# A change to a kernel

A Trainium2 kernel in raw Bass. Each change is traced through the code before it is run; then its result is given, and at the end why.

## The inputs

From the reference program:

~~~python
kernel_name = 'mk_vit_tower_cls_d2_tok_img1024_r4_af2195'
~~~

The reference program's inputs, by name, type and shape:

~~~text
x: float32 [32, 3, 96, 96]
cls_tok: float32 [1, 1, 256]
L0_tok_W: float32 [768, 256]
L0_tok_b: float32 [256]
L0_attn_Wq: float32 [256, 256]
L0_attn_bq: float32 [256]
L0_attn_Wk: float32 [256, 256]
L0_attn_bk: float32 [256]
L0_attn_Wv: float32 [256, 256]
L0_attn_bv: float32 [256]
L0_attn_dist_emb: float32 [511, 16]
L0_attn_Wo: float32 [256, 256]
L0_attn_bo: float32 [256]
L0_attn_ln_gamma: float32 [256]
L0_attn_ln_beta: float32 [256]
L0_ffn_ln1_g: float32 [256]
L0_ffn_ln1_b: float32 [256]
L0_ffn_ln2_g: float32 [256]
L0_ffn_ln2_b: float32 [256]
L0_ffn_Wq: float32 [256, 256]
L0_ffn_bq: float32 [256]
L0_ffn_Wk: float32 [256, 256]
L0_ffn_bk: float32 [256]
L0_ffn_Wv: float32 [256, 256]
L0_ffn_bv: float32 [256]
L0_ffn_Wo: float32 [256, 256]
L0_ffn_bo: float32 [256]
L0_ffn_Wr: float32 [256, 8]
L0_ffn_br: float32 [8]
L0_ffn_e_w1: float32 [8, 256, 1024]
L0_ffn_e_b1: float32 [8, 1024]
L0_ffn_e_w2: float32 [8, 1024, 256]
L0_ffn_e_b2: float32 [8, 256]
L1_attn_Wq: float32 [256, 256]
L1_attn_bq: float32 [256]
L1_attn_Wk: float32 [256, 256]
L1_attn_bk: float32 [256]
L1_attn_Wv: float32 [256, 256]
L1_attn_bv: float32 [256]
L1_attn_Wo: float32 [256, 256]
L1_attn_bo: float32 [256]
L1_attn_m: float32 [16]
L1_ffn_qw: float32 [256, 256]
L1_ffn_qb: float32 [256]
L1_ffn_kw: float32 [256, 64]
L1_ffn_kb: float32 [64]
L1_ffn_vw: float32 [256, 64]
L1_ffn_vb: float32 [64]
L1_ffn_ow: float32 [256, 256]
L1_ffn_ob: float32 [256]
L1_ffn_gate_w: float32 [256, 8]
L1_ffn_w1: float32 [8, 256, 512]
L1_ffn_w2: float32 [8, 512, 256]
L1_ffn_norm1_w: float32 [256]
L1_ffn_norm2_w: float32 [256]
~~~

## The kernel

This version passes the check below. Parts that the changes do not touch are left out, as marked.

~~~python
from contextlib import ExitStack
import numpy as np
import concourse.bass as bass
from concourse import mybir
F32 = mybir.dt.float32
I32, U32 = mybir.dt.int32, mybir.dt.uint32
ALU = mybir.AluOpType
ACT = mybir.ActivationFunctionType
AX = mybir.AxisListType
IMAGES, PER = 32, 3
GROUPS = -(-IMAGES // PER)
PATCH, SIDE = 16, 6
SEQ = SIDE * SIDE + 1
TOK = PER * SEQ
E, HEADS, HD = 256, 16, 16
CT = E // 128
HC = HEADS // CT
PK = 3 * PATCH * PATCH // 128
K0, K1 = (SEQ + 1) // 2, SEQ // 2
HS = SEQ * HEADS
# ... lines 21 to 24 left out
EXPERTS = 8
F0, F1 = 1024, 512
CAPACITY = int(1.25 * IMAGES * SEQ * 2 / EXPERTS)
LAST_REAL = (IMAGES - (GROUPS - 1) * PER) * SEQ
# ... lines 29 to 34 stand in the diff
MASKED = -1e30
ROWS = ["a_bo", "a_g", "a_b", "f_bo", "l_bq", "l_bk", "l_bv", "l_bo", "g_ob", "g_n1", "g_n2"]
COLS = ["a_bq", "a_bk", "a_bv", "f_g1", "f_b1", "f_g2", "f_b2", "f_bq", "f_bk", "f_bv",
# ... lines 38 to 40 left out
def build_tower(nc, A):
    ctx = ExitStack()
    with ctx:
        def sb(name, shape, dtype=F32):
            return ctx.enter_context(nc.sbuf_tensor("sb_" + name, shape, dtype))
        def sem(name):
            return ctx.enter_context(nc.semaphore(name))
        bank = [ctx.enter_context(nc.psum_tensor(f"bank{i}", [128, 512], F32)) for i in range(8)]
        ident = sb("ident", [128, 128])
        head_of_row = sb("head_of_row", [128, HC])
        third_of_head = sb("third_of_head", [TOK, HEADS])
        causal = sb("causal", [TOK, SEQ])
        of_image = sb("of_image", [TOK, PER])
        same_head = sb("same_head", [128, 128])
# ... lines 55 to 67 stand in the diff
        wtok = sb("wtok", [128, PK, E])
        base = sb("base", [TOK, E])
        relq = sb("relq", [128, REL, HC])
        relk = sb("relk", [128, REL, HC])
# ... lines 72 to 79 stand in the diff
        def col(name, c):
# ... lines 81 to 87 stand in the diff
        GATE = sb("GATE", [TOK, GROUPS, EXPERTS])
        slot = sb("slot", [TOK, EXPERTS, GROUPS], U32)
        entry = sb("entry", [TOK, EXPERTS, GROUPS, 2])
        plan_f = sb("plan_f", [1, 2, 3, EXPERTS + 1])
        plan = sb("plan", [1, 2, 3, EXPERTS + 1], I32)
# ... lines 93 to 106 stand in the diff
        SUM_dram = nc.dram_tensor("SUM_dram", [GROUPS * TOK + TILE, E], F32, kind="Internal").ap()
        LIST_dram = [nc.dram_tensor(f"LIST_dram{i}", [EXPERTS * SLOTS[i], 2], F32, kind="Internal").ap()
                     for i in range(2)]
        rel_scratch = {n: nc.dram_tensor("scratch_" + n, [2, TOK, REL * HEADS], F32, kind="Internal").ap()
                       for n in ("q", "k")}
        def of_group(t, g, width=E):
            return t[:, bass.ds(g * width, width)]
        DVE_LINKS = {"rel": 10, "causal": 7, "gqa": 8}
        POOL_LINKS = {"rel": 2, "causal": 2, "gqa": 2}
        def attention(tag, banks, same_buffers=None):
# ... lines 117 to 122 left out
            for n, shape in dict(
                    xin=[TOK, E], h0=[TOK, E], res=[TOK, E], hold=[TOK, E], work=[TOK, E], work2=[TOK, E],
                    xT=[128, CT, TOK], qT=[128, CT, TOK], kT=[128, CT, TOK], qM=[128, CT, PER, TOK],
                    kB=[128, CT, TOK, HC], vB=[TOK, PER, E], sc=[TOK, HS], pr=[TOK, HS],
# ... lines 127 to 131 left out
            for n in ("x3", "xin", "xT_psum", "xT", "qk_psum", "v_psum", "qT", "kT", "qM", "kB", "vB", "s_psum",
                      "shifted", "exped", "probs", "pT_psum", "pT", "c_psum", "cx", "cT_psum", "cT", "o_psum",
                      "stat", "rstd", "stat2", "rstd2", "in2", "bias_in", "done", "dve", "pool"):
                L["s_" + n] = sem(f"{tag}_{n}")
            return L
        a1 = attention("rel", bank[0:4])
# ... lines 138 to 143 stand in the diff
        nT = sb("nT", [128, CT, TOK])
        gT = sb("gT", [128, CT, TOK])
        ln = dict(b=bank[0:4])
        kb_flat = a1["kB"][:].rearrange("p c t h -> p (c t h)")
# ... lines 148 to 154 left out
        for n in ("stat", "rstd", "xin", "xT_psum", "xT", "qkv_psum", "qkv", "squares", "norm2", "norm", "qn",
                  "km", "qT_psum", "qT", "kv_psum", "kv", "cT_psum", "cT", "o_psum", "bias_in", "done", "dve",
                  "pool"):
            ln["s_" + n] = sem("cos_" + n)
        LN_LINKS = 2
        s_const = sem("s_const")
        s_patch = sem("s_patch")
        s_tok = sem("s_tok")
        s_qe_psum = sem("s_qe_psum")
        s_qe = sem("s_qe")
        s_qe_out = [sem(f"s_qe_out{i}") for i in range(2)]
        s_rel_in = sem("s_rel_in")
        s_relsum = sem("s_relsum")
        s_nT_psum = sem("s_nT_psum")
        s_nT = sem("s_nT")
        s_log = sem("s_log")
        s_lg = sem("s_lg")
        s_scale = sem("s_scale")
        s_scale2 = sem("s_scale2")
        s_gT_psum = sem("s_gT_psum")
        s_gT = sem("s_gT")
        s_glog = sem("s_glog")
        s_glg = sem("s_glg")
# ... lines 178 to 184 stand in the diff
        s_tie_listed = sem("s_tie_listed")
# ... lines 186 to 192 stand in the diff
        s_shifted0 = sem("s_shifted0")
        s_y_sum = sem("s_y_sum")
        s_links = sem("s_links")
        RING = 4
# ... lines 197 to 201 left out
        s_fin_stat = sem("s_fin_stat")
        s_fin_rstd = sem("s_fin_rstd")
        s_fin = sem("s_fin")
        s_out = sem("s_out")
        s_fin_pool = sem("s_fin_pool")
        fin = dict(st=sb("fin_st", [TOK, GROUPS, 6]), mv=sb("fin_mv", [TOK, GROUPS, 2]),
                              va=sb("fin_va", [TOK, GROUPS]), rs=sb("fin_rs", [TOK, GROUPS]))
        loads = [(ident, A["c_ident"]), (head_of_row, A["c_head_of_row"]), (third_of_head, A["c_third"]),
# ... lines 210 to 216 stand in the diff
        carriers = [0]
        def idle_element():
            carriers[0] += 1
            return idle[0:1, carriers[0] - 1:carriers[0]]
        def carry_dve():
            nc.vector.memset(idle_element(), 0.0)
        def carry_pool():
# ... lines 224 to 265 stand in the diff
                    .then_inc(s_weights[b], 16)
                eng.dma_start(b_dn[b][:], A["eb2"][bass.ds(e, 1)].rearrange("o n -> (o n)").partition_broadcast(TILE))\
                    .then_inc(s_weights[b], 16)
        @block.sync
        def _(sp):
            for dst, src in loads:
                sp.dma_start(dst[:], src[:]).then_inc(s_const, 16)
            sp.dma_start(rows[:].rearrange("p r e -> p (r e)"),
                         A["rows"].rearrange("r e -> (r e)").partition_broadcast(TOK)).then_inc(s_const, 16)
            sp.dma_start(br0[:], A["br0"].partition_broadcast(TOK)).then_inc(s_const, 16)
            def send_relative(n):
                for i, way in enumerate(("q", "k")):
                    sp.wait_ge(s_qe, 6 * n + 3 * i + 3)
                    dst = rel_scratch[way][0]
                    sp.dma_start(dst, qe[:, i, :]).then_inc(s_qe_out[i], 16)
                for i, way in enumerate(("q", "k")):
                    sp.wait_ge(s_qe_out[i], 16 * (n + 1))
                    src = rel_scratch[way]
                    wide = REL * HEADS
                    for j in range(PER):
# ... lines 286 to 290 left out
                        dst = relb[j * SEQ:(j + 1) * SEQ, i, :]
                        if way == "k":
                            dst = dst.rearrange("p (r h) -> p r h", h=HEADS)
                        sp.dma_start(dst, bass.AP(tensor=src.tensor, offset=at, ap=ap)).then_inc(s_rel_in, 16)
            def relative_block(n, last=False):
                if not last:
                    sp.wait_ge(s_tok, n + 1)
                    at = bass.ds(n + 1, 1)
                    sp.dma_start(patches, A["xT"][at].rearrange("o p k t -> p (o k) t")).then_inc(s_patch, 16)
# ... lines 300 to 305 stand in the diff
            relative_block(GROUPS - 1, last=True)
            def lists(M):
                i_ = M["i"]
                sp.wait_ge(M["s_plan"], 1)
                sp.wait_ge(M["s_listed"], 16 * 2 * GROUPS)
                if M is m0:
                    more = sp.value_load(ties[0:1, 0:1], min_val=0, max_val=EXPERTS * IMAGES * SEQ)
# ... lines 313 to 336 stand in the diff
            def groups_of(t, lo, hi):
                return t[:, lo * E:hi * E].rearrange("t (g e) -> t g e", e=E)
            lists(m0)
# ... lines 340 to 345 stand in the diff
            sp.dma_start(A["out"], H[:]).then_inc(s_out, 16)
            sp.wait_ge(s_out, 16)
        @block.tensor
        def _(pe):
            def transpose_in(L, n):
# ... lines 351 to 354 left out
                last.then_inc(L["s_xT_psum"], 1)
# ... lines 356 to 364 left out
            def project_values(L, n, p):
                pe.wait_ge(L["s_x3"], L["at"] + n + 1)
                for j in range(PER):
                    dst = (L["b"][0][0:TOK, j * E:(j + 1) * E] if j < 2 else L["b"][3][0:TOK, 0:E])
# ... lines 369 to 371 left out
            def scores(L, n):
                pe.wait_ge(L["s_kB"], L["at"] + n + 1)
                pe.wait_ge(L["s_qM"], L["at"] + n + 1)
                for b, (lo, hi) in enumerate(((0, K0), (K0, SEQ))):
                    dst = L["b"][1 + b][0:TOK, 0:(hi - lo) * HEADS].rearrange("p (k h) -> p k h", h=HEADS)
                    for j in range(PER):
                        for c in range(CT):
                            last = nc.tensor.matmul(dst[:, :, c * HC:(c + 1) * HC], L["qM"][:, c, j, :],
                                                    L["kB"][:, c, j * SEQ + lo:j * SEQ + hi, :],
                                                    start=(j == 0 and c == 0), stop=(j == PER - 1 and c == CT - 1),
                                                    skip_group_check=True)
                last.then_inc(L["s_s_psum"], 1)
            def transpose_probs(L, n):
                pe.wait_ge(L["s_probs"], L["at"] + n + 1)
                for t in range(CHUNKS):
                    w = min(HPC * SEQ, HS - t * HPC * SEQ)
                    dst = L["b"][0 if t < 3 else 3][0:w, (t % 3) * TOK:(t % 3 + 1) * TOK]
                    last = nc.tensor.transpose(dst, L["pr"][:, t * HPC * SEQ:t * HPC * SEQ + w], ident[0:TOK, 0:TOK])
                last.then_inc(L["s_pT_psum"], 1)
            def contexts(L, n):
                pe.wait_ge(L["s_pT"], L["at"] + n + 1)
                for j in range(PER):
                    dst = L["b"][1][0:SEQ, j * E:(j + 1) * E] if j < 2 else L["b"][2][0:SEQ, 0:E]
# ... lines 395 to 425 left out
            def distances(n):
                pe.wait_ge(a1["s_qT"], n + 1)
                pe.wait_ge(a1["s_kT"], n + 1)
                for i, (x, table) in enumerate(((a1["qT"], relq), (a1["kT"], relk))):
                    for part in range(3):
# ... lines 431 to 434 left out
                        dst = a1["b"][1 + u % 2][0:TOK, 0:(hi - lo) * HEADS]
                        dst = dst.rearrange("p (r h) -> p r h", h=HEADS)
# ... lines 437 to 502 left out
            def rank(M):
# ... lines 504 to 506 left out
                nc.tensor.matmul(bank[0][0:TOK, 0:n], before[:, :], tmp8[1][:].rearrange(flat), start=True, stop=False)
                nc.tensor.matmul(bank[0][0:TOK, 0:n], ones[:, :], tmp8[2][:].rearrange(flat), start=False, stop=True)
                nc.tensor.matmul(bank[0][0:TOK, n:n + EXPERTS], ones[:, :], tmp8[1][:, GROUPS - 1, :], start=True, stop=False)
                nc.tensor.matmul(bank[0][0:TOK, n:n + EXPERTS], ones[:, :], tmp8[2][:, GROUPS - 1, :], start=False, stop=True)\
                    .then_inc(M["s_rank_psum"], 1)
            def experts(M):
                nf, width = M["nf"], M["width"]
# ... lines 514 to 553 stand in the diff
                if not first:
                    pe.wait_ge(ln["s_done"], n)
                pe.wait_ge(ln["s_xin"], n + 1)
                for c in range(CT):
                    last = nc.tensor.transpose(ln["b"][0][:, c * TOK:(c + 1) * TOK], ln["xin"][:, c * 128:(c + 1) * 128],
                                               ident[0:TOK, 0:TOK])
                last.then_inc(ln["s_xT_psum"], 1)
# ... lines 561 to 639 left out
        def _(act):
            def copy_scaled(L, n, p=None):
                act.wait_ge(L["s_xT_psum"], L["at"] + n + 1)
# ... lines 643 to 646 left out
                for c in range(CT):
                    last = nc.scalar.activation(L["xT"][:, c, :], L["b"][0][:, c * TOK:(c + 1) * TOK], ACT.Identity,
                                                bias=col(p + "_b1", c), scale=col(p + "_g1", c))
                last.then_inc(L["s_xT"], 1)
            def queries_keys(L, n, bq, bk):
                act.wait_ge(L["s_qk_psum"], L["at"] + n + 1)
                for src, dst, bias, s in ((L["b"][1], L["qT"], bq, L["s_qT"]), (L["b"][2], L["kT"], bk, L["s_kT"])):
                    for c in range(CT):
                        last = nc.scalar.activation(dst[:, c, :], src[:, c * TOK:(c + 1) * TOK], ACT.Identity,
                                                    bias=col(bias, c))
# ... lines 657 to 673 left out
            def ctx_T(L, n, bv):
                act.wait_ge(L["s_cT_psum"], L["at"] + n + 1)
                for c in range(CT):
                    last = nc.scalar.activation(L["cT"][:, c, :], L["b"][0][:, c * TOK:(c + 1) * TOK], ACT.Identity,
                                                bias=col(bv, c))
# ... lines 679 to 688 left out
            def normed_T(n, first=False):
                act.wait_ge(s_nT_psum, n + 1)
                for c in range(CT):
                    last = nc.scalar.activation(nT[:, c, :], a2["b"][0][:, c * TOK:(c + 1) * TOK], ACT.Identity,
                                                bias=col("f_b2", c), scale=col("f_g2", c))
                last.then_inc(s_nT, 1)
                act.wait_ge(a2["s_in2"], n + 1)
                act.dma_start(X_dram[bass.ds(n * TOK, TOK)], a2["work2"][:]).then_inc(s_rows, 16)
                act.wait_ge(a2["s_done"], n + 1)
                act.dma_start(SUM_dram[bass.ds(n * TOK, TOK)], of_group(H, n)).then_inc(s_rows, 16)
            act.dma_start(LIST_dram[0], A["c_list0"]).then_inc(s_init, 16)
            act.dma_start(LIST_dram[1], A["c_list1"]).then_inc(s_init, 16)
# ... lines 701 to 733 left out
            nc.scalar.activation(tmp8[1][:], tmp8[0][:], ACT.Exp).then_inc(m0["s_exp"], 1)
            def gelus(M, norm, bias):
# ... lines 736 to 746 stand in the diff
                                                    ACT.Identity if norm else ACT.Copy, **kw)
                    last.then_inc(M["s_x_T"], 1)
                    for f in range(nf):
                        act.wait_ge(M["s_up"], u * nf + f + 1)
# ... lines 751 to 765 stand in the diff
            gelus(m0, True, True)
            nc.scalar.activation(inv_scale[:, 0, :], cols[:, COLS.index("l_m"), :], ACT.Sigmoid)\
                .then_inc(s_scale, 1)
            act.wait_ge(s_scale, 1)
            nc.scalar.activation(inv_scale[:, 1, :], inv_scale[:, 0, :], ACT.Exp, scale=-float(np.log(SEQ)))\
                .then_inc(s_scale2, 1)
            def cos_1(n):
                act.wait_ge(ln["s_xT_psum"], n + 1)
# ... lines 774 to 786 left out
            def src_T(n):
# ... lines 788 to 791 left out
                act.dma_start(X_dram[bass.ds(n * TOK, TOK)], a3["work2"][:]).then_inc(s_rows, 16)
                act.dma_start(SUM_dram[bass.ds(n * TOK, TOK)], a3["work2"][:]).then_inc(s_rows, 16)
# ... lines 794 to 826 left out
            nc.scalar.activation(tmp8[0][:], LOGITS[:], ACT.Sigmoid).then_inc(m1["s_exp"], 1)
            gelus(m1, False, False)
        @block.vector
        def _(dve):
# ... lines 831 to 851 left out
            def causal_pre(n, first=False):
# ... lines 853 to 858 left out
                normed(a2["res"][:], of_group(H, n), a2["mv"][:, 0:1], a2["rs"][:, 0:1]).then_inc(a2["s_xin"], 1)
            def keys(L, n):
                dve.wait_ge(L["s_kT"], L["at"] + n + 1)
                k = L["kT"][:].rearrange("p c t -> p (c t)")
                nc.vector.tensor_tensor(
                    L["kB"][:].rearrange("p c t h -> p (c t) h"), k[:, :, None].to_broadcast([128, CT * TOK, HC]),
                    head_of_row[:, None, :].to_broadcast([128, CT * TOK, HC]), ALU.mult).then_inc(L["s_kB"], 1)
# ... lines 866 to 874 left out
            def shift(L, n, extra):
                dve.wait_ge(L["s_s_psum"], L["at"] + n + 1)
                for b, (lo, hi) in enumerate(((0, K0), (K0, SEQ))):
                    s = L["b"][1 + b][0:TOK, 0:(hi - lo) * HEADS].rearrange("p (k h) -> p k h", h=HEADS)
                    o = L["sc"][:, lo * HEADS:hi * HEADS].rearrange("p (k h) -> p k h", h=HEADS)
                    if extra == "rel":
                        ins = nc.vector.tensor_tensor(o, s, relb[:, 0, lo * HEADS:hi * HEADS]
                                                      .rearrange("p (k h) -> p k h", h=HEADS), ALU.add)
                    elif extra == "causal":
                        ins = nc.vector.tensor_tensor(o, s, causal[:, lo:hi, None].to_broadcast(
# ... lines 885 to 924 left out
            def logits_in(n, s_in, s_done_, src, bias):
                dve.wait_ge(s_in, n + 1)
                dst = LOGITS[:].rearrange("p g e -> p (g e)")[:, bass.ds(n * EXPERTS, EXPERTS)]
# ... lines 928 to 941 left out
            def gqa_post(n):
# ... lines 943 to 952 left out
                nc.vector.scalar_tensor_tensor(a3["work2"][:], a3["work"][:], a3["rs2"][:, 0:1], row("g_n1"),
                                               ALU.mult, ALU.mult).then_inc(a3["s_in2"], 1)
# ... lines 955 to 1010 left out
            dve.wait_ge(m0["s_exp"], 1)
# ... lines 1012 to 1023 left out
            def route(M):
                i_ = M["i"]
                def lk(ins):
                    mlink(ins)
                lk(nc.vector.tensor_scalar(chosen[:, GROUPS - 1, :], chosen[:, GROUPS - 1, :], real[:, 0:1], None, ALU.mult))
                lk(nc.vector.memset(prefix[:, 0, :], 0.0))
                for g in range(1, GROUPS):
                    ins = nc.vector.tensor_tensor(prefix[:, g, :], prefix[:, g - 1, :], chosen[:, g - 1, :], ALU.add)
# ... lines 1032 to 1047 left out
                for k in range(2):
                    ins = entries(lk, k)
                    if k == 0:
                        lk(ins)
                ins.then_inc(M["s_entries"], 1)
                whole = M["tiles"] - 1
                count = bank[0][0:1, n:n + EXPERTS]
                tiles, at, last = (plan_f[0:1, i_, j, :] for j in range(3))
# ... lines 1056 to 1063 stand in the diff
                lk(nc.vector.memset(at[:, 0:1], 0.0))
                if M is m0:
                    lk(nc.vector.tensor_reduce(ties_f[:], count, AX.X, ALU.add))
                    lk(nc.vector.tensor_scalar(ties[:], ties_f[:], -2.0 * IMAGES * SEQ, None, ALU.add))
                for e in range(EXPERTS):
                    lk(nc.vector.tensor_tensor(at[:, e + 1:e + 2], at[:, e:e + 1], tiles[:, e:e + 1], ALU.add))
                nc.vector.tensor_copy(plan[0:1, i_, :, :], plan_f[0:1, i_, :, :]).then_inc(M["s_plan"], 1)
                dve.wait_ge(M["s_plan"], 1)
                if M is m0:
# ... lines 1073 to 1078 left out
                    with dve.If(more > 0):
                        for k in range(2, EXPERTS):
                            ins = entries(tie_link, k)
                            if k < EXPERTS - 1:
                                tie_link(ins)
                        ins.then_inc(s_tie_entries, 1)
# ... lines 1085 to 1108 stand in the diff
            dve.wait_ge(s_back[1], 16)
            def cos_pre(n):
                nc.vector.bn_stats(ln["st"][:], of_group(H, n)).then_inc(ln["s_dve"], 1)
                dve.wait_ge(ln["s_dve"], n * LN_LINKS + 1)
                carry_dve()
                nc.vector.bn_aggr(ln["mv"][:], ln["st"][:]).then_inc(ln["s_stat"], 1)
                dve.wait_ge(ln["s_rstd"], n + 1)
                normed(ln["xin"][:], of_group(H, n), ln["mv"][:, 0:1], ln["rs"][:, 0:1]).then_inc(ln["s_xin"], 1)
# ... lines 1117 to 1144 left out
            def cos_post(n):
                dve.wait_ge(ln["s_o_psum"], n + 1)
                dve.wait_ge(ln["s_bias_in"], n + 1)
                nc.vector.tensor_tensor(of_group(H, n), ln["b"][0][0:TOK, 0:E], ln["hold"][:], ALU.add).then_inc(ln["s_done"], 1)
# ... lines 1149 to 1174 left out
            dve.sem_inc(s_glg, 1)
# ... lines 1176 to 1188 left out
            dve.wait_ge(m1["s_exp"], 1)
# ... lines 1190 to 1226 left out
        def _(pool):
# ... lines 1228 to 1256 left out
                    last = nc.gpsimd.tensor_copy(L["qM"][:, :, j, j * SEQ:(j + 1) * SEQ],
                                                 L["qT"][:, :, j * SEQ:(j + 1) * SEQ])
# ... lines 1259 to 1280 left out
            def add_rows(M):
                i_ = M["i"]
# ... lines 1283 to 1289 left out
                def wait_alone():
                    pool.sem_inc(s_idle, 1)
                pool.wait_ge(m0["s_added"], 16)
                pool.wait_ge(m1["s_added"], 16)
# ... lines 1294 to 1297 left out
                if M is m0:
                    more = pool.value_load(ties[0:1, 0:1], min_val=0, max_val=EXPERTS * IMAGES * SEQ)
                    with pool.If(more > 0):
                        pool.wait_ge(s_tie_entries, 1)
                        for k in range(2, EXPERTS):
                            list_tokens(k, s_tie_listed)
# ... lines 1304 to 1327 stand in the diff
            for i, value in enumerate((EPS, EPS_A, EPS_R)):
                nc.gpsimd.memset(eps[:, i:i + 1], value)
            nc.gpsimd.memset(ones[:], 1.0)
            nc.gpsimd.memset(a2["qM"][:], 0.0)
            nc.gpsimd.memset(a1["qM"][:], 0.0).then_inc(s_zeroed, 1)
# ... lines 1333 to 1374 left out
            def cos_bias(n, first=False):
                if not first:
                    pool.wait_ge(ln["s_done"], n)
                nc.gpsimd.tensor_tensor(ln["hold"][:], of_group(H, n), row("l_bo"), ALU.add).then_inc(ln["s_bias_in"], 1)
# ... lines 1379 to 1427 left out
def _layout(i):
# ... lines 1429 to 1435 left out
    base = np.empty((PER, SEQ, E), f)
# ... lines 1437 to 1439 left out
    a["wtok"] = _by_tile(i["L0_tok_W"])
# ... lines 1441 to 1459 left out
    last = emb.shape[0] // 2
# ... lines 1461 to 1473 left out
    p, t = np.arange(128), np.arange(TOK)
    a["c_ident"] = np.eye(128, dtype=f)
    a["c_head_of_row"] = (p[:, None] // HD == np.arange(HC)).astype(f)
    a["c_third"] = (t[:, None] // SEQ == np.arange(HEADS) % HPC).astype(f)
    a["c_causal"] = np.where(np.arange(SEQ) > t[:, None] % SEQ, f(MASKED), f(0))
    a["c_of_image"] = (t[:, None] // SEQ == np.arange(PER)).astype(f)
# ... lines 1480 to 1487 stand in the diff
    entry[..., 0] = t[:, None, None] + TOK * np.arange(GROUPS)
    a["c_entry"] = entry.view(f)
    for k, n in enumerate(SLOTS):
        empty = np.zeros((EXPERTS * n, 2), np.int32)
        empty[:, 0] = GROUPS * TOK + np.arange(EXPERTS * n) % TILE
# ... lines 1493 to 1496 left out
def kernel(**inputs):
# ... lines 1498 to 1501 left out
    A = {n: nc.dram_tensor("in_" + n, v.shape, mybir.dt.from_np(v.dtype), kind="ExternalInput").ap()
         for n, v in arrays.items()}
    A["out"] = nc.dram_tensor("out", (TOK, GROUPS * E), F32, kind="ExternalOutput").ap()
# ... lines 1505 to 1508 left out
~~~

## The check

Each version is built for the chip and then run in the instruction-level simulator with its race detector on. The run must end, and the outputs must be finite and agree with the reference within bounds. A version can fail by a data race, a semaphore race, a deadlock, NaN or inf, wrong values, a read of memory that it has not written, or a refusal by the build. The simulator fills memory that was never written with NaN and refuses most reads of bytes that still belong to an earlier tile.

## Change 1, to the kernel above

~~~diff
--- before.py
+++ after.py
@@ -29,6 +29,7 @@
 TILE = 128
 TILES = (-(-IMAGES * SEQ // TILE), -(-CAPACITY // TILE))
 AHEAD = 4
+BUFS = 3
 SLOTS = tuple(n * TILE for n in TILES)
 FAR = 2 ** 20
 EPS, EPS_A, EPS_R = 1e-5, 1e-12, 1e-6
@@ -55,13 +56,12 @@
         before = sb("before", [TOK, TOK])
         ones = sb("ones", [TOK, TOK])
         half = sb("half", [TOK, 1])
-        idle = sb("idle", [1, 128])
+        idle = sb("idle", [1, 160])
         eps = sb("eps", [TOK, 3])
         rev8 = sb("rev8", [TOK, EXPERTS])
         slot_base = sb("slot_base", [TOK, 2, EXPERTS])
         real = sb("real", [TOK, 1])
         fulls = sb("fulls", [1, TILES[0] - 1])
-        row_step = sb("row_step", [1, 2, EXPERTS])
         rows = sb("rows", [TOK, len(ROWS), E])
         cols = sb("cols", [128, len(COLS), CT])
         mats = sb("mats", [128, len(MATS), CT, E])
@@ -72,8 +72,8 @@
         wr0 = sb("wr0", [128, CT, EXPERTS])
         wr1 = sb("wr1", [128, CT, EXPERTS])
         br0 = sb("br0", [TOK, EXPERTS])
-        b_up = [sb(f"b_up{i}", [128, F0 // 128]) for i in range(2)]
-        b_dn = [sb(f"b_dn{i}", [TILE, E]) for i in range(2)]
+        b_up = [sb(f"b_up{i}", [128, F0 // 128]) for i in range(BUFS)]
+        b_dn = [sb(f"b_dn{i}", [TILE, E]) for i in range(BUFS)]
         inv_scale = sb("inv_scale", [128, 2, CT])
         def row(name):
             return rows[:, ROWS.index(name), :]
@@ -81,7 +81,8 @@
             return cols[:, COLS.index(name), c:c + 1]
         def mat(name, c, lo=0, hi=E):
             return mats[:, MATS.index(name), c, lo:hi]
-        H = sb("H", [TOK, GROUPS * E])
+        H_all = sb("H", [128, GROUPS * E])
+        H = H_all[0:TOK, :]
         SRC_all = sb("SRC", [128, GROUPS * E])
         SRC = SRC_all[0:TOK, :]
         LOGITS = sb("LOGITS", [TOK, GROUPS, EXPERTS])
@@ -93,14 +94,12 @@
         ties_f = sb("ties_f", [1, 1])
         ties = sb("ties", [1, 1], I32)
         over = sb("over", [1, EXPERTS, TILES[0] - 1])
-        in_list = sb("in_list", [TILE, 2])
-        out_list = sb("out_list", [TILE, 2])
-        x_rows = sb("x_rows", [TILE, E])
+        lists_in = [sb(f"list{i}", [TILE, TILES[0], 2]) for i in range(BUFS)]
+        out_row = sb("out_row", [TILE, 1])
         x_T = sb("x_T", [128, CT, TILE])
-        y_sum = sb("y_sum", [TILE, E])
-        y_rows = sb("y_rows", [TILE, E])
         w_up = [sb(f"w_up{i}", [128, CT * F0]) for i in range(2)]
         w_dn = [sb(f"w_dn{i}", [128, F0 // 128 * E]) for i in range(2)]
+        up3, dn3 = (H_all, SRC_all[:, F1 * CT:]), (SRC_all, SRC_all)
         mid_flat = sb("mid", [128, 2 * REL * HEADS + 2 * HS])
         mid = mid_flat[:, 0:F0 // 128 * TILE].rearrange("p (f t) -> p f t", t=TILE)
         X_dram = nc.dram_tensor("X_dram", [GROUPS * TOK + TILE, E], F32, kind="Internal").ap()
@@ -138,6 +137,10 @@
         a2 = attention("causal", bank[4:8])
         a3 = attention("gqa", bank[4:8], same_buffers=a2)
         s_zeroed = sem("s_zeroed")
+        rows_flat = a1["kB"][:].rearrange("p c t h -> p (c t h)")
+        x_rows = [[rows_flat[:, (2 * i + j) * E:(2 * i + j + 1) * E] for j in range(2)] for i in range(BUFS)]
+        y_flat = a1["qM"][:].rearrange("p c j t -> p (c j t)")
+        y_sum, y_rows = y_flat[:, 0:E], y_flat[:, E:2 * E]
         patches = SRC_all[:, 0:PK * TOK].rearrange("p (k t) -> p k t", t=TOK)
         qe = mid_flat[0:TOK, 0:2 * REL * HEADS].rearrange("p (i r) -> p i r", i=2)
         relb = mid_flat[0:TOK, 2 * REL * HEADS:2 * REL * HEADS + 2 * HS].rearrange("p (i r) -> p i r", i=2)
@@ -178,7 +181,7 @@
         s_rows = sem("s_rows")
         s_idle = sem("s_idle")
         s_init = sem("s_init")
-        s_weights = [sem(f"s_weights{i}") for i in range(2)]
+        s_weights = [sem(f"s_weights{i}") for i in range(BUFS)]
         s_back = [sem(f"s_back{i}") for i in range(2)]
         s_tie_links = sem("s_tie_links")
         s_tie_entries = sem("s_tie_entries")
@@ -186,7 +189,7 @@
         def mixture(i, width):
             M = dict(i=i, tag=f"moe{i}", width=width, nf=width // 128, tiles=TILES[i], slots=SLOTS[i])
             for n in ("exp", "chosen", "rank_psum", "plan", "entries", "listed", "up", "act",
-                      "in_list", "x_rows", "xT_psum", "x_T", "down", "out_list", "y", "added"):
+                      "list", "x_rows", "xT_psum", "x_T", "down", "y", "added"):
                 M["s_" + n] = sem(f"moe{i}_{n}")
             return M
         m0, m1 = mixture(0, F0), mixture(1, F1)
@@ -210,7 +213,7 @@
                  (causal, A["c_causal"]), (of_image, A["c_of_image"]), (same_head, A["c_same_head"]),
                  (before, A["c_before"]), (rev8, A["c_rev8"]),
                  (slot_base, A["c_slot_base"]), (real, A["c_real"]), (fulls, A["c_fulls"]),
-                 (row_step, A["c_row_step"]), (entry, A["c_entry"]), (base, A["base"]), (wtok, A["wtok"]),
+                 (entry, A["c_entry"]), (base, A["base"]), (wtok, A["wtok"]),
                  (cols, A["cols"]), (relq, A["relq"]), (relk, A["relk"]), (wr0, A["wr0"]), (wr1, A["wr1"]),
                  (mats, A["mats"])]
         N_LOADS = len(loads) + 2
@@ -224,42 +227,62 @@
             nc.gpsimd.tensor_tensor(idle_element(), half[0:1, :], half[0:1, :], ALU.add)
         def carry_pe(free):
             nc.tensor.matmul(free[0:1, 0:1], ident[:, 0:1], ident[:, 0:1], start=True, stop=True)
-        def walk(eng, M, tile, expert=None):
+        def walk(eng, M, tile, unroll=False):
             i_ = M["i"]
-            with eng.Fori(0, EXPERTS // 2) as i:
-                for b in range(2):
-                    e = 2 * i + b
-                    n = eng.value_load(plan[0:1, i_, 0, bass.ds(e, 1)], min_val=1, max_val=M["tiles"])
-                    at = eng.value_load(plan[0:1, i_, 1, bass.ds(e, 1)], min_val=0, max_val=M["tiles"] * EXPERTS)
-                    if expert:
-                        expert(i, b, e, at)
-                    tile(i, b, e, 0, at)
-                    for t in range(1, min(AHEAD, M["tiles"])):
-                        with eng.If(n > t):
-                            tile(i, b, e, t, at + t)
-                    if M["tiles"] > AHEAD:
-                        with eng.If(n > AHEAD):
-                            with eng.Fori(AHEAD, M["tiles"]) as t:
+            def expert(i, b):
+                e = BUFS * i + b
+                if b > 1:
+                    e = nc.s_assert_within(e, 0, EXPERTS - 1)
+                n = eng.value_load(plan[0:1, i_, 0, bass.ds(e, 1)], min_val=1, max_val=M["tiles"])
+                at = eng.value_load(plan[0:1, i_, 1, bass.ds(e, 1)], min_val=0, max_val=M["tiles"] * EXPERTS)
+                tile(i, b, e, 0, 0, at)
+                for t in range(1, min(AHEAD, M["tiles"])):
+                    with eng.If(n > t):
+                        tile(i, b, e, t, t % 2, at + t)
+                if M["tiles"] > AHEAD:
+                    with eng.If(n > AHEAD):
+                        if unroll:
+                            for t in range(AHEAD, M["tiles"]):
                                 with eng.If(n > t):
-                                    tile(i, b, e, t, at + t)
+                                    tile(i, b, e, t, t % 2, at + t)
+                        else:
+                            with eng.Fori(AHEAD, M["tiles"], 2) as t:
+                                for k in range(2):
+                                    with eng.If(n > t + k):
+                                        tile(i, b, e, t + k, k, at + (t + k))
                                 eng.nop()
-                            eng.nop()
+                        eng.nop()
+            with eng.Fori(0, -(-EXPERTS // BUFS)) as i:
+                for b in range(BUFS):
+                    if b < EXPERTS % BUFS:
+                        expert(i, b)
+                    else:
+                        with eng.If(i < EXPERTS // BUFS):
+                            expert(i, b)
+                eng.nop()
+        def is_first(t):
+            return isinstance(t, int) and t == 0
         def tiles_so_far(eng, M):
             return eng.value_load(plan[0:1, M["i"], 1, EXPERTS:EXPERTS + 1], min_val=EXPERTS,
                                   max_val=M["tiles"] * EXPERTS)
         def after_first(eng, i, b, t, what):
-            if b == 0 and isinstance(t, int) and t == 0:
+            if b == 0 and is_first(t):
                 with eng.If(i > 0):
                     what()
             else:
                 what()
         block = ctx.enter_context(nc.Block())
         LOADS = (4, 2)
-        def weights_there(M, i):
-            return 16 * (LOADS[0] * (i + 1) if M is m0 else LOADS[0] * EXPERTS // 2 + LOADS[1] * (i + 1))
+        def weights_there(M, i, b):
+            before_ = 0 if M is m0 else LOADS[0] * len(range(b, EXPERTS, BUFS))
+            return 16 * (before_ + LOADS[M["i"]] * (i + 1))
+        def up_of(M, b):
+            return w_up[b] if b < 2 else up3[M["i"]]
+        def down_of(M, b):
+            return w_dn[b] if b < 2 else dn3[M["i"]]
         def load_expert(eng, M, e, b):
             up, down = (A["e_w1"], A["e_w2"]) if M is m0 else (A["g_w1"], A["g_w2"])
-            for dst, src in ((w_up[b][:, 0:CT * M["width"]], up), (w_dn[b][:, 0:M["nf"] * E], down)):
+            for dst, src in ((up_of(M, b)[:, 0:CT * M["width"]], up), (down_of(M, b)[:, 0:M["nf"] * E], down)):
                 eng.dma_start(dst, src[bass.ds(e, 1)].rearrange("o p n -> p (o n)")).then_inc(s_weights[b], 16)
             if M is m0:
                 eng.dma_start(b_up[b][:], A["eb1"][bass.ds(e, 1)].rearrange("o p n -> p (o n)"))\
@@ -300,6 +323,7 @@
                 send_relative(n)
             sp.dma_start(patches, A["xT"][0]).then_inc(s_patch, 16)
             load_expert(sp, m0, 0, 0)
+            load_expert(sp, m0, 1, 1)
             relative_block(0)
             with sp.Fori(1, GROUPS - 1) as n:
                 relative_block(n)
@@ -313,24 +337,17 @@
                     with sp.If(more > 0):
                         sp.wait_ge(s_tie_listed, 16 * (EXPERTS - 2) * GROUPS)
                     sp.nop()
-                def out_of(u, slot_):
-                    sp.wait_ge(M["s_added"], 16 * u)
-                    sp.dma_start(out_list[:], LIST_dram[i_][bass.ds(slot_, TILE)]).then_inc(M["s_out_list"], 16)
-                def tile(i, b, e, t, u):
-                    sp.wait_ge(M["s_xT_psum"], u + 1)
-                    sp.dma_start(in_list[:], LIST_dram[i_][bass.ds(e * M["slots"] + t * TILE, TILE)])\
-                        .then_inc(M["s_in_list"], 16)
-                    def before_it():
-                        if isinstance(t, int) and t == 0:
-                            out_of(u, sp.value_load(plan[0:1, i_, 2, bass.ds(e, 1)], min_val=0,
-                                                    max_val=EXPERTS * M["slots"] - TILE))
-                        else:
-                            out_of(u, e * M["slots"] + (t - 1) * TILE)
-                    after_first(sp, i, b, t, before_it)
+                def tile(i, b, e, t, parity, u):
+                    if is_first(t):
+                        with sp.If(i > 0):
+                            at = sp.value_load(plan[0:1, i_, 1, bass.ds(nc.s_assert_within(e - 2, 1, EXPERTS - 1), 1)],
+                                               min_val=0, max_val=M["tiles"] * EXPERTS)
+                            sp.wait_ge(M["s_added"], 16 * (at + 1))
+                        sp.dma_start(lists_in[b][:, 0:M["tiles"], :],
+                                     LIST_dram[i_][bass.ds(e * M["slots"], M["slots"])]
+                                     .rearrange("(t p) w -> p t w", p=TILE)).then_inc(M["s_list"], 16)
                 walk(sp, M, tile)
                 u = tiles_so_far(sp, M)
-                out_of(u, sp.value_load(plan[0:1, i_, 2, EXPERTS:EXPERTS + 1], min_val=0,
-                                        max_val=EXPERTS * M["slots"] - TILE))
                 sp.wait_ge(M["s_added"], 16 * (u + 1))
             def sum_rows(lo, hi):
                 return SUM_dram[lo * TOK:hi * TOK].rearrange("(g t) e -> t g e", t=TOK)
@@ -340,6 +357,7 @@
             sp.dma_start(groups_of(H, 0, 1), sum_rows(0, 1)).then_inc(s_back[0], 16)
             sp.dma_start(groups_of(H, 1, GROUPS), sum_rows(1, GROUPS)).then_inc(s_back[1], 16)
             load_expert(sp, m1, 0, 0)
+            load_expert(sp, m1, 1, 1)
             lists(m1)
             sp.dma_start(groups_of(SRC, 0, GROUPS), sum_rows(0, GROUPS)).then_inc(s_back[0], 16)
             sp.wait_ge(s_fin, GROUPS)
@@ -514,40 +532,39 @@
                 pe.wait_ge(M["s_plan"], 1)
                 def down(u, f, b):
                     pe.wait_ge(M["s_act"], RING + u * nf + f + 1)
-                    return nc.tensor.matmul(bank[5][:, 0:E], mid[:, f, :], w_dn[b][:, f * E:(f + 1) * E],
+                    return nc.tensor.matmul(bank[5][:, 0:E], mid[:, f, :], down_of(M, b)[:, f * E:(f + 1) * E],
                                             start=(f == 0), stop=(f == nf - 1))
                 def tail(u, b):
                     down(u, nf - 2, b)
                     down(u, nf - 1, b).then_inc(M["s_down"], 1)
-                def tile(i, b, e, t, u):
+                def tile(i, b, e, t, parity, u):
                     pe.wait_ge(M["s_x_rows"], 16 * (u + 1))
                     carry_pe(bank[4])
                     pe.wait_ge(M["s_x_T"], u + 1)
                     carry_pe(bank[4])
                     for c in range(CT):
-                        last = nc.tensor.transpose(bank[4][:, c * TILE:(c + 1) * TILE], x_rows[:, c * 128:(c + 1) * 128],
-                                                   ident[:, :])
+                        last = nc.tensor.transpose(bank[4][:, c * TILE:(c + 1) * TILE],
+                                                   x_rows[b][parity][:, c * 128:(c + 1) * 128], ident[:, :])
                     last.then_inc(M["s_xT_psum"], 1)
-                    start = isinstance(t, int) and t == 0
-                    after_first(pe, i, b, t, lambda: tail(u - 1, 1 - b if start else b))
-                    if start:
-                        pe.wait_ge(s_weights[b], weights_there(M, i))
+                    after_first(pe, i, b, t, lambda: tail(u - 1, (b - 1) % BUFS if is_first(t) else b))
+                    if is_first(t):
+                        pe.wait_ge(s_weights[b], weights_there(M, i, b))
                     pe.wait_ge(M["s_x_T"], u + 2)
                     for f in range(nf):
                         pe.wait_ge(M["s_act"], RING + u * nf + f - 3)
                         for c in range(CT):
                             at = c * width + f * 128
-                            last = nc.tensor.matmul(bank[f % RING][:, 0:TILE], w_up[b][:, at:at + 128], x_T[:, c, :],
+                            last = nc.tensor.matmul(bank[f % RING][:, 0:TILE], up_of(M, b)[:, at:at + 128], x_T[:, c, :],
                                                     start=(c == 0), stop=(c == CT - 1))
                         last.then_inc(M["s_up"], 1)
                         if f == 2:
                             pe.wait_ge(M["s_y"], u + 1)
                         if f >= 2:
                             down(u, f - 2, b)
-                pe.sem_inc(M["s_xT_psum"], 1)
+                pe.sem_inc(M["s_xT_psum"], 2)
                 pe.sem_inc(M["s_down"], 1)
                 walk(pe, M, tile)
-                tail(tiles_so_far(pe, M) - 1, 1)
+                tail(tiles_so_far(pe, M) - 1, (EXPERTS - 1) % BUFS)
             rank(m0)
             experts(m0)
             def cos_block_1(n, first=False):
@@ -736,11 +753,10 @@
                 nf = M["nf"]
                 act.sem_inc(M["s_act"], RING)
                 act.wait_ge(M["s_plan"], 1)
-                def tile(i, b, e, t, u):
-                    start = isinstance(t, int) and t == 0
-                    if start and bias:
-                        act.wait_ge(s_weights[b], weights_there(M, i))
-                    act.wait_ge(M["s_xT_psum"], u + 2)
+                def tile(i, b, e, t, parity, u):
+                    if is_first(t) and bias:
+                        act.wait_ge(s_weights[b], weights_there(M, i, b))
+                    act.wait_ge(M["s_xT_psum"], u + 3)
                     for c in range(CT):
                         kw = dict(bias=col("f_b2", c), scale=col("f_g2", c)) if norm else {}
                         last = nc.scalar.activation(x_T[:, c, :], bank[4][:, c * TILE:(c + 1) * TILE],
@@ -751,15 +767,15 @@
                         kw = dict(bias=b_up[b][:, f:f + 1]) if bias else {}
                         nc.scalar.activation(mid[:, f, :], bank[f % RING][:, 0:TILE], ACT.Gelu, **kw)\
                             .then_inc(M["s_act"], 1)
-                        if f == 2 and start:
+                        if f == 2 and is_first(t):
                             def load_next():
                                 act.wait_ge(M["s_down"], u + 1)
                                 act.wait_ge(M["s_y"], u + 1)
-                                load_expert(act, M, nc.s_assert_within(e + 1, 1, EXPERTS - 1), 1 - b)
-                            if b == 0:
+                                load_expert(act, M, nc.s_assert_within(e + 2, 2, EXPERTS - 1), (b + 2) % BUFS)
+                            if b == BUFS - 1:
                                 load_next()
                             else:
-                                with act.If(i < EXPERTS // 2 - 1):
+                                with act.If(i < EXPERTS // BUFS):
                                     load_next()
                 act.sem_inc(M["s_x_T"], 1)
                 walk(act, M, tile)
@@ -1056,8 +1072,7 @@
                 lk(nc.vector.tensor_tensor(over[:, :, 0:whole], count[:, :, None].to_broadcast([1, EXPERTS, whole]),
                                            fulls[:, None, 0:whole].to_broadcast([1, EXPERTS, whole]), ALU.is_gt))
                 lk(nc.vector.tensor_reduce(tiles[:, 0:EXPERTS], over[:, :, 0:whole], AX.X, ALU.add))
-                lk(nc.vector.scalar_tensor_tensor(last[:, 1:EXPERTS + 1], tiles[:, 0:EXPERTS], float(TILE),
-                                                  row_step[:, i_, :], ALU.mult, ALU.add))
+                lk(nc.vector.tensor_copy(last[:, 1:EXPERTS + 1], tiles[:, 0:EXPERTS]))
                 lk(nc.vector.tensor_scalar(tiles[:, 0:EXPERTS], tiles[:, 0:EXPERTS], 1.0, None, ALU.add))
                 lk(nc.vector.memset(tiles[:, EXPERTS:EXPERTS + 1], 0.0))
                 lk(nc.vector.memset(last[:, 0:1], 0.0))
@@ -1085,24 +1100,36 @@
                         dve.wait_ge(s_tie_entries, 1)
                     dve.nop()
             def weigh(M, bias):
-                def out_of(u, b):
+                def out_of(u, b, t):
                     dve.wait_ge(M["s_down"], u + 1)
-                    dve.wait_ge(M["s_out_list"], 16 * u)
+                    carry_dve()
+                    dve.wait_ge(M["s_added"], 16 * u)
+                    carry_dve()
+                    entry_ = lists_in[b][:].rearrange("p t w -> p (t w)")
+                    nc.vector.tensor_copy(out_row[:].bitcast(U32), entry_[:, bass.ds(t * 2, 1)].bitcast(U32))
                     src = bank[5][:, 0:E]
                     if bias:
                         nc.vector.tensor_tensor(y_sum[:], src, b_dn[b][:], ALU.add).then_inc(s_y_sum, 1)
                         dve.wait_ge(s_y_sum, u)
                         src = y_sum[:]
-                    nc.vector.tensor_scalar(y_rows[:], src, out_list[:, 1:2], None, ALU.mult).then_inc(M["s_y"], 1)
-                def tile(i, b, e, t, u):
-                    start = isinstance(t, int) and t == 0
-                    after_first(dve, i, b, t, lambda: out_of(u, 1 - b if start else b))
-                    if start and bias:
-                        dve.wait_ge(s_weights[b], weights_there(M, i))
+                    nc.vector.tensor_scalar(y_rows[:], src, entry_[:, bass.ds(t * 2 + 1, 1)], None, ALU.mult)\
+                        .then_inc(M["s_y"], 1)
+                def last_of(e):
+                    return dve.value_load(plan[0:1, M["i"], 2, e:e + 1] if isinstance(e, int) else
+                                          plan[0:1, M["i"], 2, bass.ds(e, 1)], min_val=0, max_val=M["tiles"] - 1)
+                def tile(i, b, e, t, parity, u):
+                    if is_first(t):
+                        after_first(dve, i, b, t, lambda: out_of(u, (b - 1) % BUFS, last_of(e)))
+                        dve.wait_ge(M["s_list"], 16 * (BUFS * i + b + 1))
                         carry_dve()
+                        if bias:
+                            dve.wait_ge(s_weights[b], weights_there(M, i, b))
+                            carry_dve()
+                    else:
+                        out_of(u, b, t - 1)
                 dve.sem_inc(M["s_y"], 1)
                 walk(dve, M, tile)
-                out_of(tiles_so_far(dve, M), 1)
+                out_of(tiles_so_far(dve, M), (EXPERTS - 1) % BUFS, last_of(EXPERTS))
             route(m0)
             weigh(m0, True)
             dve.wait_ge(s_back[0], 16)
@@ -1304,24 +1331,31 @@
                     pool.nop()
                 pool.wait_ge(s_rows, 32 * GROUPS * (i_ + 1))
                 def out_of(u):
-                    pool.wait_ge(M["s_y"], u + 1)
+                    pool.wait_ge(M["s_y"], u)
                     wait_alone()
                     pool.indirect_dma_start(
-                        out=SUM_dram, out_offset=bass.IndirectOffsetOnAxis(ap=out_list[:, 0:1].bitcast(U32), axis=0),
+                        out=SUM_dram, out_offset=bass.IndirectOffsetOnAxis(ap=out_row[:, 0:1].bitcast(U32), axis=0),
                         in_=y_rows[:], in_offset=None, compute_op=ALU.add, bounds_check=GROUPS * TOK + TILE - 1,
                         oob_is_err=True).then_inc(M["s_added"], 16)
-                def tile(i, b, e, t, u):
-                    pool.wait_ge(M["s_in_list"], 16 * (u + 1))
-                    wait_alone()
+                def tile(i, b, e, t, parity, u):
+                    if is_first(t):
+                        pool.wait_ge(M["s_list"], 16 * (BUFS * i + b + 1))
+                        wait_alone()
                     pool.wait_ge(M["s_xT_psum"], u + 1)
                     wait_alone()
                     pool.indirect_dma_start(
-                        out=x_rows[:], out_offset=None, in_=X_dram,
-                        in_offset=bass.IndirectOffsetOnAxis(ap=in_list[:, 0:1].bitcast(U32), axis=0))\
+                        out=x_rows[b][parity][:], out_offset=None, in_=X_dram,
+                        in_offset=bass.IndirectOffsetOnAxis(ap=lists_in[b][:, t, 0:1].bitcast(U32), axis=0))\
                         .then_inc(M["s_x_rows"], 16)
-                    after_first(pool, i, b, t, lambda: out_of(u))
-                walk(pool, M, tile)
-                out_of(tiles_so_far(pool, M))
+                    if t < 2 and b < 2:
+                        with pool.If(u > 1):
+                            out_of(u)
+                    else:
+                        out_of(u)
+                walk(pool, M, tile, unroll=True)
+                u = tiles_so_far(pool, M)
+                out_of(u)
+                out_of(u + 1)
             pool.dma_start(X_dram[GROUPS * TOK:], A["c_spare"]).then_inc(m0["s_added"], 16)
             pool.dma_start(SUM_dram[GROUPS * TOK:], A["c_spare"]).then_inc(m1["s_added"], 16)
             nc.gpsimd.memset(half[:], -0.5)
@@ -1480,8 +1514,8 @@
     a["c_same_head"] = (p[:, None] // HD == p // HD).astype(f)
     a["c_before"] = (t[:, None] < t).astype(f)
     expert = np.arange(EXPERTS)
-    a["c_row_step"] = np.stack([expert * n for n in SLOTS]).astype(f)[None]
-    a["c_slot_base"] = np.broadcast_to(a["c_row_step"] - f(FAR), (TOK, 2, EXPERTS))
+    first_slot = np.stack([expert * n for n in SLOTS]).astype(f)
+    a["c_slot_base"] = np.broadcast_to(first_slot - f(FAR), (TOK, 2, EXPERTS))
     a["c_real"] = (t[:, None] < LAST_REAL).astype(f)
     a["c_fulls"] = (np.arange(1, TILES[0]) * TILE).astype(f)[None]
     entry = np.zeros((TOK, EXPERTS, GROUPS, 2), np.int32)
~~~

### Trace

1. The diff, hunk by hunk.
   - `BUFS = 3`. `idle` grows to 160, and `row_step` goes. `b_up` and `b_dn` become three.
   - `H_all` has 128 rows, with `H` its first 111. `lists_in` (three) and `out_row` replace `in_list` and `out_list`.
   - `up3` and `dn3` lie in `H_all` and `SRC_all`. `x_rows` is six slices of `a1["kB"]`; `y_sum` and `y_rows` lie in `a1["qM"]`.
   - `s_weights` becomes three. `s_list` replaces `s_in_list` and `s_out_list`.
   - `walk` goes by threes, with tile parity and an unrolled form for Pool.
   - SP loads one whole list per expert, and preloads experts 0 and 1.
   - PE adds 2 to `s_xT_psum`; ACT waits for `u + 3` and loads expert e+2.
   - DVE's `last` becomes a tile index, and `weigh` copies `out_row`.
   - Pool gathers one tile further ahead and adds two tiles behind. The host constant `c_row_step` goes.

2. Sizes. TILES[0] = ceil(1184/128) = 10; CAPACITY = 370, so TILES[1] = 3. `H_all` and `SRC_all` have 11*256 = 2816 columns. For m0 the third expert needs 2048 columns of each. For m1, `up3` takes SRC columns 1024–2047 and `dn3` 0–1023, disjoint. `kB` has 2*111*8 = 1776 columns against 6*256 = 1536. `qM` has 666 against 512. Space falls in x_rows/y by about 3 KiB and grows by about 1.3 KiB, so SBUF does not grow. These fit.

3. Do weights written into `H_all` run over a live H? ACT's `load_next` waits `s_down >= u + 1` and `s_y >= u + 1` after f == 2 of tile u, so an `s_up` of that tile has happened. That needs `s_x_rows`, and Pool's gathers come after `pool.wait_ge(s_rows, 32 * GROUPS * (i_ + 1))`. H's copies into SUM_dram are counted there. H is refilled only after SP sees the last `s_added`. Closed.

4. The walk. i = 0, 1, 2; b = 0, 1 always run and b = 2 only for i < 2, so the experts are 0..7. Loads: expert 0 at i=0 loads e=2 into slot 2; expert 2 loads e=4 into slot 1; expert 5 loads e=7 into slot 1; experts 6 and 7 load nothing. Slot (b+2)%3 held e-1, whose last down matmul is covered by `s_down >= u + 1`. `weights_there` for m1 starts from 4*3, 4*3 and 4*2 loads, which agrees.

5. Carriers. `weigh` now calls `carry_dve` per traced tile: m0 has 18 tile bodies and m1 has 9, giving 36+2+6 and 18+2+3 = 67, against 2 before. Whether the total stays within 160 depends on left-out callers, so this cannot be decided here.

6. Output side. `out_of(u, ...)` on DVE handles tile u-1. It waits `s_added >= 16*u`; 16 comes from the spare copy, so u-1 adds, tiles 0..u-2, are done. That frees `out_row` and `y_rows`. Pool's `out_of(u)` waits `s_y >= u`, which with the preset 1 means tile u-2 was scaled. The end calls u and u+1 finish the last two tiles. `last[e]` is tiles[e-1] before the +1, the last tile's index. These counts agree.

7. List reuse. For i > 0 SP reads the start of expert e-2, which equals the end of expert e-3, the slot's former owner. `16 * (at + 1)` covers that expert's last add. Pool issues this add two tiles later, no later than the tile before expert e's first, so no cycle forms.

8. x_rows reuse. Pool waits `s_xT_psum >= u + 1` with preset 2, so tiles 0..u-2 are transposed. Slot [b][parity] was last used by tile u-2 of the same expert, or three experts back. The bytes are free.

9. That same wait sets how many gathers are in flight. Before, preset 1 made gather u wait for tile u-1's transpose, which itself needed gather u-1 complete: one at a time. Now gather 0 passes at `s_xT_psum` = 2 >= 1, and gather 1 at 2 >= 2. If expert 0 has two tiles, or expert 1 supplies tile 1, Pool can issue both with only the list wait between. Both carry `.then_inc(M["s_x_rows"], 16)`. PE waits `s_x_rows >= 16` for tile 0. Can gather 1's increments fill it? The Trainium skill's DMA page says a DMA's 16 are separate increments from engines finishing independently, and that with two DMAs in flight on one semaphore a wait for 16*(k+1) can pass before DMA k has landed. Nothing holds gather 1 until PE has seen 16, so the wait is ambiguous.

10. `s_list` is the same case, more plainly. At i = 0 the block `with sp.If(i > 0)` is skipped, so SP issues lists 0, 1 and 2 back to back, on every run. SP's bodies for later tiles hold no wait. All three do `.then_inc(M["s_list"], 16)`. Pool and DVE wait `16 * (BUFS * i + b + 1)`, that is 16 for expert 0. For list 0 alone the count could be, say, 9 of its own and 7 of list 1. Is there a line between issues that orders them? For b=0 to b=1 there are value_loads, Ifs (the one on `i > 0` skipped), a `Fori` with nops and the next `dma_start`. None waits on `s_list`. The same queue gives no completion order by that page.

11. Contrast with other semaphores. `s_weights` has one per buffer and waits for a total of all its loads. `s_back` and `s_qe_out` are split in two where two transfers are waited for separately. `s_added` is serialised by DVE's `s_added >= 16*u` before `s_y`. So only `s_list` and `s_x_rows` have partial waits over concurrent DMAs.

12. Ranking. The `s_list` wait is met first, at the first expert of m0, on every schedule: three increments in flight against a wait for the first. `s_x_rows` follows at tile 0. The data consequence would be a list read before it has landed, but the ambiguous wait itself is what is expected to be reported. The carrier count and SP's empty If bodies remain undecided build risks. The forecast is a semaphore race on `s_list`.

Verdict before the run: it fails with a semaphore race (chance of passing: 10 in 100).

### Result

The version failed with a semaphore race.

~~~text
SemaphoreRace: DVE (I-6380) waits for semaphore $224 moe0_list >= 16, which can be met by SP (I-231) (incremented it to 16) and also by SP (I-332) (incremented it to 32): on hardware the wait may pass after either.
~~~

## Trying a fix

Step 10: SP (I-231) and SP (I-332) are unordered list loads on `moe0_list`, so DVE's wait for 16 is ambiguous. Step 9 gives `s_x_rows` the same slip. Each issuer must wait for one landing before its next issue, which needs no added semaphore and keeps both prefetches.

~~~diff
--- before.py
+++ after.py
@@ -347,4 +347,5 @@
                                      LIST_dram[i_][bass.ds(e * M["slots"], M["slots"])]
                                      .rearrange("(t p) w -> p t w", p=TILE)).then_inc(M["s_list"], 16)
+                        sp.wait_ge(M["s_list"], 16 * (BUFS * i + b + 1))
                 walk(sp, M, tile)
                 u = tiles_so_far(sp, M)
@@ -1353,4 +1354,6 @@
                     else:
                         out_of(u)
+                    pool.wait_ge(M["s_x_rows"], 16 * (u + 1))
+                    wait_alone()
                 walk(pool, M, tile, unroll=True)
                 u = tiles_so_far(pool, M)
~~~

Each later list or gather is now issued after the increments that the earlier wait counts, so no partial wait can be filled by a later DMA. Neither landing depends on later work, so no cycle forms. Pool gains one `s_idle` increment per tile. The remaining risk is a second fault behind the first: an ordering in the aliased buffers, or `out_row`, whose copy carries no increment of its own. Chance of passing: 72 in 100.

The patched version passed the check.

The pass confirms that the two waits together leave no ambiguous count and no cycle; neither was tested alone, and the patched version was not run on a chip. It cures the fault, giving up overlap among list loads and among gathers. A gather may still start before the previous tile is transposed. "Each issuer must wait for one landing before its next issue" is too strong: for the lists, one semaphore per buffer would also do.

## Why change 1 failed

The deciding rule is in the message, and the Trainium skill's DMA page states it too: engines of one DMA finish independently, so a shared count can be filled by a later DMA's early completions. An increment that a wait does not count is safe when it is ordered after the increments that the wait counted. The added waits supply that order.

The result on a chip could be wrong: DVE or Pool could read a list not fully landed, and the page records stale reads in this arrangement. In the earlier passing kernel, `sp.wait_ge(M["s_xT_psum"], u + 1)` before each `in_list` load kept one load in flight. With one preset, Pool's wait for `u + 1` on the same semaphore did so for the gathers.

The trace in hindsight. Step 10 decided it: three loads back to back on one semaphore, against a wait for the first.

Step 9's second fault, two gathers on `s_x_rows`, is not in the failing run's message, which names only `moe0_list`. The patched version lacks it: `pool.wait_ge(M["s_x_rows"], 16 * (u + 1))` ends every tile, so one gather is in flight at a time. No run tested that fault alone.

Step 5 rested on left-out callers. The pass with `idle` still at 160 settles the doubt, as it does for the build risk of SP's empty If bodies in step 12.

To carry over. When a change lets several DMAs that share a completion semaphore be in flight together, look for a wait that counts only some of them: it does not show which have landed. Among such DMAs, an increment that the wait does not count must be ordered after the wait, or after the increments that the wait counted.
